# A change to a kernel

A Trainium2 kernel in raw Bass. Each change is traced through the code before it is run; then its result is given, and at the end why.

## The inputs

The reference program's inputs, by name, type and shape:

~~~text
L0_attn_x: float32 [8, 512, 256]
L0_attn_norm_w: float32 [256]
L0_attn_norm_b: float32 [256]
L0_attn_in_w: float32 [256, 1024]
L0_attn_in_b: float32 [1024]
L0_attn_conv_w: float32 [512, 4]
L0_attn_conv_b: float32 [512]
L0_attn_bc_w: float32 [512, 32]
L0_attn_bc_b: float32 [32]
L0_attn_dtr_w: float32 [512, 16]
L0_attn_dtr_b: float32 [16]
L0_attn_dt_w: float32 [16, 512]
L0_attn_dt_b: float32 [512]
L0_attn_out_w: float32 [512, 256]
L0_attn_out_b: float32 [256]
L0_ffn_wqkv: float32 [2, 256, 1536]
L0_ffn_q_scale: float32 [2, 64]
L0_ffn_k_scale: float32 [2, 64]
L0_ffn_wo: float32 [2, 512, 256]
L0_ffn_ln_g: float32 [2, 256]
L0_ffn_ln_b: float32 [2, 256]
L0_ffn_w1: float32 [2, 256, 1364]
L0_ffn_b1: float32 [2, 1364]
L0_ffn_w2: float32 [2, 682, 256]
L0_ffn_b2: float32 [2, 256]
L1_attn_Wq: float32 [256, 1024]
L1_attn_Wk: float32 [256, 1024]
L1_attn_Wv: float32 [256, 1024]
L1_attn_Wf: float32 [256, 1024]
L1_attn_Wb: float32 [256, 16]
L1_attn_A_log: float32 [16]
L1_attn_dt_bias: float32 [1024]
L1_attn_Wg: float32 [256, 1024]
L1_attn_bg: float32 [1024]
L1_attn_Wo: float32 [1024, 256]
L1_attn_norm_w: float32 [64]
L1_ffn_W1: float32 [1024, 256]
L1_ffn_W2: float32 [256, 1024]
L1_ffn_ln_g: float32 [256]
L1_ffn_ln_b: float32 [256]
L1_ffn_router_W: float32 [128, 256]
L1_ffn_router_b: float32 [128]
L1_ffn_raw_U: float32 [128, 256]
L1_ffn_raw_V: float32 [128, 256]
L1_ffn_gamma: float32 [1, 1, 256]
~~~

## The kernel

This version passes the check below. Parts that the changes do not touch are left out, as marked.

~~~python
from contextlib import ExitStack
import numpy as np
import concourse.bass as bass
from concourse import mybir
F32 = mybir.dt.float32
BF16 = mybir.dt.bfloat16
ACT = mybir.ActivationFunctionType
ALU = mybir.AluOpType
AX = mybir.AxisListType.X
P = 128
B, L, H = 8, 512, 256
NT = L // P
# ... lines 13 to 15 left out
INNER, NS, CONV, DTR = 512, 16, 4, 16
IC = INNER // P
DEPTH, NH, DH, WIN = 2, 8, 64, 128
FI = NH * DH
FC = FI // P
HID = int(H * 4 * 2 / 3)
UC = -(-HID // P)
LAST = HID - (UC - 1) * P
QK_SCALE = 8.0
LH, LD = 16, 64
KD = LH * LD
KC = KD // P
NB, FF, TOPK, TAU, UNIT_EPS = 128, 1024, 8, 10.0, 1e-6
FFC = FF // P
def shape_constants():
    half = np.arange(0, DH, 2, dtype=np.float32)
# ... lines 32 to 41 left out
    rope = np.stack([cos * scale * QK_SCALE, sin * scale * QK_SCALE, cos / scale, sin / scale])
    rope = rope.reshape(4, NT, P, DH).transpose(2, 0, 1, 3)
    i = np.arange(P)
    far = -3.0e38
    window = np.stack([np.where(i[None, :] >= i[:, None], 0.0, far), np.where(i[None, :] <= i[:, None], 0.0, far)], 1)
    after = (i[None, :] > i[:, None]).astype(np.float32)
# ... lines 48 to 59 left out
class Banks:
    def __init__(self, products, banks, filled, emptied):
        self.banks, self.filled_sem, self.emptied_sem = banks, filled, emptied
# ... lines 63 to 71 left out
    def claim(self, pe, key):
        before = self.place[key] - len(self.banks)
        if before >= 0:
            pe.wait_ge(self.emptied_sem[self.by[before]], self.nth[before])
        return self.bank(key)
    def filled(self, eng, key):
        eng.wait_ge(self.filled_sem, self.place[key] + 1)
        return self.bank(key)
    def emptied(self, eng, key):
        i = self.place[key]
        eng.wait_ge(self.emptied_sem[self.by[i]], self.nth[i])
class Chain:
    def __init__(self, eng, sem):
        self.eng, self.sem, self.count = eng, sem, 0
# ... lines 86 to 89 left out
def split3(ap, n):
    return ap.rearrange("p (a b) -> p a b", a=n)
def spread(column, shape):
    return column.unsqueeze(2).to_broadcast(shape)
def end_of_turn(eng, arrived, go):
    eng.drain().then_inc(arrived, 1)
    eng.wait_ge(go, 1)
    eng.sem_clear(go)
# ... lines 98 to 106 stand in the diff
    return [4 * (p // 2) + 2 * i + p % 2 for i in range(2)]
def block_products():
    out = [(("hT", 0, t), "act") for t in range(NT)]
    out += [(("q", 0, 0), "dve"), (("k", 0, 0), "dve"), (("v", 0, 0), "act")]
    for l in range(DEPTH):
# ... lines 112 to 118 stand in the diff
            out += [(("wo", l, t), "dve")]
        out += [(("nT", l, t), "act") for t in range(NT)]
        for f in range(UC):
            out += [(("gate", l, f), "act"), (("up", l, f), "dve")]
        if l + 1 < DEPTH:
# ... lines 124 to 138 left out
def stage_one(nc, w, mid, consts):
    with ExitStack() as ctx:
        def sb(name, shape, dt=F32):
            return ctx.enter_context(nc.sbuf_tensor("one_" + name, shape, dt))
        turn_sems = []
        def sem(name, per_turn=True):
            s = ctx.enter_context(nc.semaphore("one_" + name))
            if per_turn:
                turn_sems.append(s)
# ... lines 148 to 154 stand in the diff
        dt_w = sb("dt_w", [DTR, INNER])
        out_b = sb("out_b", [1, H])
        ones = sb("ones", [1, P])
        wqkv = sb("wqkv", [P, DEPTH, HC, 3 * FI])
        wo = sb("wo", [P, DEPTH, FC, H])
        w1 = sb("w1", [P, DEPTH, HC, 2 * HID])
# ... lines 161 to 169 left out
        rope = sb("rope", [P, DEPTH, 4, NT, DH])
# ... lines 171 to 175 left out
        xf = sb("xf", [P, NT, H])
        xs = sb("xs", [P, NT, H])
# ... lines 178 to 181 left out
        qT = sb("qT", [P, PAIRS, P])
        kT = sb("kT", [P, 2, PAIRS, P])
        sm = sb("sm", [P, PAIRS, 2, 2 * P])
        scales = sm[:, 0, 0, 0:2 * DEPTH * DH].rearrange("p (i l d) -> p i l d", i=2, l=DEPTH)
        hid = sb("hid", [P, UC * L])
# ... lines 187 to 192 stand in the diff
        stat = sb("stat", [P, NT, 6])
        mv = sb("mv", [P, NT, 2])
# ... lines 195 to 198 left out
        nmax = sb("nmax", [P, PAIRS, 2])
        rsum = sb("rsum", [P, PAIRS, 2])
# ... lines 201 to 218 left out
        FB = Banks(block_products(), [ps[:, i, :] for i in range(5)], sem("blk_filled"),
                   {"act": sem("blk_act_emptied"), "dve": sem("blk_dve_emptied")})
        MB = Banks(ssm_products(), [ps[:, 5 + i, :] for i in range(3)], sem("ssm_filled"),
                   {"act": sem("ssm_act_emptied"), "dve": sem("ssm_dve_emptied")})
        x_loaded = sem("x_loaded")
        stored = sem("stored")
        shifted = [[sem(f"shifted_{l}_{t}") for t in range(NT)] for l in range(DEPTH)]
        x_again = sem("x_again")
# ... lines 227 to 232 left out
        sq_ready = sem("sq_ready")
        ssq_ready = sem("ssq_ready")
# ... lines 235 to 241 stand in the diff
        xa_ready = sem("xa_ready")
        pre_ready = sem("pre_ready")
# ... lines 244 to 252 left out
        gated_ready = sem("gated_ready")
        def const(name):
# ... lines 255 to 261 stand in the diff
            (bcr_w[:, :, 64:64 + DTR], w["L0_attn_dtr_w"].rearrange("(c p) n -> p c n", p=P)),
            (dt_w[:], w["L0_attn_dt_w"]), (out_b[:], w["L0_attn_out_b"].unsqueeze(0)),
            (conv_w[:], w["L0_attn_conv_w"].rearrange("(c p) k -> p c k", p=P)),
            (small_b[0:NS, :], w["L0_attn_bc_b"][0:NS].unsqueeze(1)),
            (small_b[32:32 + NS, :], w["L0_attn_bc_b"][NS:2 * NS].unsqueeze(1)),
            (small_b[64:64 + DTR, :], w["L0_attn_dtr_b"].unsqueeze(1)),
# ... lines 268 to 293 left out
        def _(sp):
            with nc.allow_non_contiguous_dma(reason="per-feature vectors as columns, once"):
                for dst, src in weight_loads:
                    sp.dma_start(dst, src).then_inc(wload, 16)
            with sp.Fori(0, B) as b:
                sp.dma_start(xs[:], x_rows[bass.ds(b, 1)].squeeze(0)).then_inc(x_loaded, 16)
                for l in range(DEPTH):
                    for t in range(NT):
                        FB.emptied(sp, ("wo", l, t))
                        if l == 0 and t == 0:
                            MB.filled(sp, ("zT", HC - 1))
                        sp.dma_start(xs[:, t, 0:P], xf[:, t, 0:P]).then_inc(shifted[l][t], 16)
                        sp.dma_start(xs[1:P, t, P:H], xf[0:P - 1, t, P:H]).then_inc(shifted[l][t], 16)
                        before = xf[P - 1:P, t - 1, P:H] if t else zero_row
                        sp.dma_start(xs[0:1, t, P:H], before).then_inc(shifted[l][t], 16)
# ... lines 309 to 315 stand in the diff
                for s in turn_sems:
                    sp.sem_clear(s)
                for e in go:
                    sp.sem_inc(go[e], 1)
        @block.tensor
        def _(pe):
            def mm(out, lhsT, rhs, first, last):
                return pe.matmul(out, lhsT, rhs, start=first, stop=last)
            def close(product, banks):
                product.then_inc(banks.filled_sem, 1)
# ... lines 326 to 336 left out
            def ssm_project(name, first_chunk):
                for f in range(IC):
                    bank = MB.claim(pe, (name, f))
                    at = (first_chunk + f) * P
                    for c in range(HC):
                        last = mm(bank, in_w[:, c, at:at + P], zT[:, c, :], c == 0, c == HC - 1)
                    close(last, MB)
            def ssm_rows():
                pe.wait_ge(xa_ready, IC)
                bank = MB.claim(pe, ("BCR",))
                for c in range(IC):
                    last = mm(bank[0:64 + DTR, :], bcr_w[:, c, :], xa[:, c, :], c == 0, c == IC - 1)
                close(last, MB)
            def ssm_rates():
                MB.emptied(pe, ("BCR",))
                for c in range(IC):
                    bank = MB.claim(pe, ("dt", c))
                    close(mm(bank, dt_w[:, c * P:(c + 1) * P], bcr[:, 2, :], True, True), MB)
            def ssm_mean():
                bank = MB.claim(pe, ("mean",))
                pe.wait_ge(dt_ready, IC)
                for c in range(IC):
                    last = mm(bank[0:NS, :], mean_w[:], dt[:, c, :], c == 0, c == IC - 1)
                close(last, MB)
            def ssm_row(place):
                if place not in ROW_AT:
                    return
                n = ROW_AT[place]
                if n == 0:
                    pe.wait_ge(bc_split, 1)
                pick = pick3[:, n:n + 1].to_broadcast([64 + NS, P])
                for i, name in enumerate(("Brow", "Crow")):
                    bank = MB.claim(pe, (name, n))
                    close(mm(bank, pick, bc3[:, i, :], True, True), MB)
# ... lines 371 to 385 left out
            def turn_qk(l, t):
                g = l * NT + t
                for i, name in enumerate(("qT", "kT")):
                    pe.wait_ge(qk_ready, 2 * g + i + 1)
                    turn(FB, (name, l, t), lambda p: qk[:, i, p * P:(p + 1) * P], PAIRS)
            def scores(l, t):
                g = l * NT + t
                FB.emptied(pe, ("kT", l, t))
                if t == 0:
# ... lines 395 to 408 stand in the diff
                for p in range(PAIRS):
                    bank = FB.claim(pe, ("pT", l, t, p)).rearrange("p (h k q) -> p h k q", h=2, k=2)
                    pe.wait_ge(p_ready, g * PAIRS + p + 1)
                    for h in range(2):
                        for k in range(0 if t else 1, 2):
                            last = pe.transpose(bank[:, h, k, :], sm[:, p, h, k * P:(k + 1) * P], ident)
                    close(last, FB)
            def attend(l, t):
# ... lines 417 to 420 left out
                for h in range(NH):
                    rows = slice(h % 2 * DH, (h % 2 + 1) * DH)
# ... lines 423 to 453 left out
            def ssm_out():
                pe.wait_ge(gated_ready, IC)
                for i in range(NT // 2):
                    bank = MB.claim(pe, ("ssm", i))
                    for t in (2 * i, 2 * i + 1):
                        out = bank[:, (t % 2) * H:(t % 2 + 1) * H]
                        for c in range(IC):
                            mm(out, y[:, c, t * P:(t + 1) * P], out_w[:, c, :], c == 0, False)
                        last = mm(out, ones[:], out_b[:], False, True)
                    close(last, MB)
            pe.wait_ge(wload, 16 * len(weight_loads))
            pe.wait_ge(setup, 1)
            with pe.Fori(0, B):
# ... lines 467 to 470 left out
                for l in range(DEPTH):
                    turn_qk(l, 0)
                    for t in range(NT):
                        scores(l, t)
                        ssm_row((l, t, 0))
                        if t + 1 < NT:
                            project(l, t + 1, "qkv")
                        if (l, t) == (0, 0):
                            ssm_project("z", IC)
                        turn_p(l, t)
                        if (l, t) == (0, 0):
                            ssm_rows()
                        ssm_row((l, t, 1))
                        attend(l, t)
                        if (l, t) == (0, 0):
                            ssm_rates()
                        if t + 1 < NT:
                            turn_qk(l, t + 1)
                        attend_out(l, t)
                        if (l, t) == (0, 0):
# ... lines 491 to 502 stand in the diff
                        ffn_down(l, 0)
# ... lines 504 to 507 left out
                        ffn_down(l, 3)
                        project(n, 0, "v")
                        for t in range(1, NT):
                            features(n, t)
# ... lines 512 to 517 stand in the diff
            def run(out, src, func, **kw):
                return nc.scalar.activation(out, src, func, **kw)
            def free(instruction, banks):
                instruction.then_inc(banks.emptied_sem["act"], 1)
            def ssm_inputs():
                for c in range(HC):
                    free(run(zT[:, c, :], MB.filled(act, ("zT", c)), ACT.Identity,
                             scale=cols["norm_w"][:, c:c + 1], bias=cols["norm_b"][:, c:c + 1]), MB)
                for f in range(IC):
                    free(run(xb[:, f, CONV - 1:], MB.filled(act, ("xb", f)), ACT.Identity,
                             bias=cols["in_b"][:, f:f + 1]), MB)
            def ssm_silus():
                for f in range(IC):
                    act.wait_ge(conv_ready, (CONV - 1) * IC + f + 1)
                    run(xa[:, f, :], y[:, f, :], ACT.Silu).then_inc(xa_ready, 1)
                for f in range(IC):
                    free(run(xb[:, f, CONV - 1:], MB.filled(act, ("z", f)), ACT.Silu,
                             bias=cols["in_b"][:, IC + f:IC + f + 1]), MB)
            def ssm_rows():
                bank = MB.filled(act, ("BCR",))
                for i in range(3):
                    last = run(bcr[:, i, :], bank[32 * i:32 * i + NS, :], ACT.Identity,
                               bias=small_b[32 * i:32 * i + NS, :])
                free(last, MB)
            def ssm_rates():
                for c in range(IC):
                    MB.emptied(act, ("dt", c))
                    run(dt[:, c, :], dt[:, c, :], ACT.Exp).then_inc(e_ready, 1)
                for c in range(IC):
                    act.wait_ge(e_ready, c + 1)
                    run(dt[:, c, :], dt[:, c, :], ACT.Ln, bias=one[:]).then_inc(sp_ready, 1)
            def take_row(place):
                if place not in ROW_AT:
                    return
                n = ROW_AT[place]
                src = MB.filled(act, ("Brow", n))
                if n >= 2:
                    act.wait_ge(bx_ready, IC * (n - 1))
                free(run(brow[:, n % 2, :], src, ACT.Copy), MB)
            def decays(place, half=None):
                if place not in ROW_AT:
                    return
                n = ROW_AT[place]
                for c in range(IC) if half is None else range(2 * half, 2 * half + 2):
                    i = n * IC + c
                    if i == 0:
                        act.wait_ge(dt_ready, IC)
                    if i >= 4:
                        act.wait_ge(scanned, i - 3)
                    run(decay[:, i % 4, :], dt[:, c, :], ACT.Exp, scale=-(n + 1.0)).then_inc(decay_ready, 1)
# ... lines 568 to 570 left out
            def square(l, t, i):
# ... lines 572 to 577 left out
                run(sq, bank, ACT.Square).then_inc(sq_ready, 1)
            def values(l, t):
                free(run(vv[:, (l * NT + t) % 3, :], FB.filled(act, ("v", l, t)), ACT.Copy), FB)
            def turned_qk(l, t):
                for key, dst in ((("qT", l, t), qT[:]), (("kT", l, t), kT[:, (l * NT + t) % 2])):
                    free(run(dst, split3(FB.filled(act, key), PAIRS), ACT.Copy), FB)
            def attention(l, t):
                g = l * NT + t
# ... lines 586 to 595 stand in the diff
                    first, last = score_heads(p)
                    free(run(pT[:, first:last + 1:2, k:2, :], src[:, :, k:2, :], ACT.Copy), FB)
                decays((l, t, 0))
                for p in range(PAIRS):
# ... lines 600 to 606 left out
                take(1)
                if t + 1 < NT:
                    square(l, t + 1, 1)
                take(2)
                take(3)
                if (l, t) == (0, 0):
                    ssm_rows()
                take_row((l, t, 1))
                decays((l, t, 1), 0)
                free(run(oT[:], split3(FB.filled(act, ("oT", l, t)), FC), ACT.Copy), FB)
                decays((l, t, 1), 1)
                if (l, t) == (0, 0):
                    ssm_rates()
                if t + 1 < NT:
                    turned_qk(l, t + 1)
            def ffn_features(l, t):
                src = FB.filled(act, ("nT", l, t))
                for c in range(HC):
                    at = l * HC + c
                    last = run(hT_write[:, c, t * P:(t + 1) * P], src[:, c * P:(c + 1) * P], ACT.Identity,
                               scale=cols["ln_g"][:, at:at + 1], bias=cols["ln_b"][:, at:at + 1])
                free(last, FB)
            def ffn_gates(l):
# ... lines 630 to 638 stand in the diff
                    free(run(gl[0:m, f % 2, :], src[0:m, :], ACT.Gelu, bias=cols["b1"][0:m, at:at + 1]), FB)
            act.wait_ge(wload, 16 * len(weight_loads))
            act.wait_ge(setup, 1)
            with act.Fori(0, B):
                for t in range(NT):
                    features(0, t)
                square(0, 0, 0)
                square(0, 0, 1)
                values(0, 0)
                ssm_inputs()
                turned_qk(0, 0)
                ssm_silus()
                for l in range(DEPTH):
                    for t in range(NT):
                        attention(l, t)
                    for t in range(NT - 1):
                        ffn_features(l, t)
                    ffn_features(l, NT - 1)
                    ffn_gates(l)
                    if l + 1 < DEPTH:
                        n = l + 1
                        features(n, 0)
                        square(n, 0, 0)
                        square(n, 0, 1)
                        values(n, 0)
                        for t in range(1, NT):
                            features(n, t)
                        turned_qk(n, 0)
                end_of_turn(act, arrived, go["act"])
        @block.vector
        def _(dve):
            chain = Chain(dve, dve_chain)
            norms = [0]
            def tt(out, a, b, op):
                return nc.vector.tensor_tensor(out, a, b, op)
            def norm(src, dst, signal, tiles=range(NT)):
# ... lines 675 to 680 left out
                chain(last)
                nc.vector.tensor_scalar(var[:, cut], mv[:, cut, 1], LN_EPS, None, ALU.add).then_inc(var_ready, 1)
                norms[0] += 1
                dve.wait_ge(rstd_ready, norms[0])
                for t in tiles:
                    nc.vector.tensor_scalar(dst[:, t, :], src[:, t, :], mv[:, t, 0:1], rstd[:, t:t + 1],
                                            ALU.subtract, ALU.mult).then_inc(signal, 1)
            def convolve():
                for k in range(CONV):
                    for f in range(IC):
                        if k == 0:
                            MB.emptied(dve, ("xb", f))
                            ins = nc.vector.tensor_scalar(y[:, f, :], xb[:, f, 0:L], conv_w[:, f, 0:1],
                                                          cols["conv_b"][:, f:f + 1], ALU.mult, ALU.add)
                        else:
                            dve.wait_ge(conv_ready, (k - 1) * IC + f + 1)
                            ins = nc.vector.scalar_tensor_tensor(
                                out=y[:, f, :], in0=xb[:, f, k:k + L], scalar=conv_w[:, f, k:k + 1],
                                in1=y[:, f, :], op0=ALU.mult, op1=ALU.add)
                        ins.then_inc(conv_ready, 1)
            def rate_inputs():
                for c in range(IC):
                    nc.vector.tensor_scalar(dt[:, c, :], MB.filled(dve, ("dt", c)), cols["dt_b"][:, c:c + 1],
                                            20.0, ALU.add, ALU.min).then_inc(MB.emptied_sem["dve"], 1)
            def clip_rates():
                for c in range(IC):
                    dve.wait_ge(sp_ready, c + 1)
                    nc.vector.tensor_scalar(dt[:, c, :], dt[:, c, :], 0.001, 0.1, ALU.max, ALU.min)\
                        .then_inc(dt_ready, 1)
            def split_rows():
                MB.emptied(dve, ("BCR",))
                tt(bcr[:, 0, :], bcr[:, 0, :], MB.filled(dve, ("mean",))[0:NS, :], ALU.mult)\
                    .then_inc(MB.emptied_sem["dve"], 1)
                MB.emptied(dve, ("mean",))
                rows = bcr[:, 0:2, :]
                chain(nc.vector.tensor_copy(bc3[0:NS], rows))
                chain(tt(left, rows, bc3[0:NS], ALU.subtract))
                chain(nc.vector.tensor_copy(rounded, left))
                nc.vector.tensor_copy(bc3[32:32 + NS], rounded)
                tt(bc3[64:64 + NS], left, rounded, ALU.subtract).then_inc(bc_split, 1)
            def scans(place, halves=(0, 1)):
                if place not in ROW_AT:
                    return
                for half in halves:
# ... lines 725 to 732 left out
                    for i in pair:
# ... lines 734 to 738 left out
                        ins.then_inc(MB.emptied_sem["dve"] if c == IC - 1 else hc_ready, 1)
            def rotate(l, t):
                g = l * NT + t
                for i, name in enumerate("qk"):
# ... lines 743 to 749 left out
                    rows = qk[:, i, :].rearrange("p (h d) -> p h d", h=NH)
                    dve.wait_ge(sq_ready, 2 * g + i + 1)
                    tt(rows, heads, cos, ALU.mult)
                    tt(turned.rearrange("p (h s d) -> p h s d", h=NH, s=2), swapped, sin, ALU.mult)\
                        .then_inc(FB.emptied_sem["dve"], 1)
# ... lines 755 to 758 left out
            def normalize(l, t):
                g = l * NT + t
                for i in range(2):
                    rows = qk[:, i, :].rearrange("p (h d) -> p h d", h=NH)
                    dve.wait_ge(rnorm_ready, 2 * g + i + 1)
                    tt(rows, rows, spread(rnorm[:, i, :], [P, NH, DH]), ALU.mult).then_inc(qk_ready, 1)
            def attention(l, t):
                g = l * NT + t
# ... lines 767 to 781 stand in the diff
                if t + 1 < NT:
                    rotate(l, t + 1)
                scans((l, t, 0), (0,))
                if t + 1 < NT:
                    normalize(l, t + 1)
# ... lines 787 to 796 stand in the diff
                    split_rows()
            def add_rows(key, t):
                tt(xf[:, t, :], xf[:, t, :], FB.filled(dve, key)[:, 0:H], ALU.add)\
                    .then_inc(FB.emptied_sem["dve"], 1)
            def ffn_norm(l, tiles):
                for t in tiles:
                    dve.wait_ge(shifted[l][t], 16 * 3)
                norm(xs, xs, n_ready, tiles)
            def hidden(l, f):
                m = P if f < UC - 1 else LAST
                at = 2 * l * UC + f
                bank = FB.filled(dve, ("up", l, f))
                FB.emptied(dve, ("gate", l, f))
                nc.vector.scalar_tensor_tensor(
                    out=u[0:m, f, :], in0=bank[0:m, :], scalar=cols["b1"][0:m, at:at + 1],
                    in1=gl[0:m, f % 2, :], op0=ALU.add, op1=ALU.mult).then_inc(FB.emptied_sem["dve"], 1)
# ... lines 813 to 818 stand in the diff
            dve.memset(hT[:], 0.0)
            dve.memset(hid[32:64, (UC - 1) * L:UC * L], 1.0)
# ... lines 821 to 826 left out
            dve.memset(ones[:], 1.0)
            dve.memset(one[:], 1.0)
# ... lines 829 to 834 stand in the diff
            for l in range(DEPTH):
                for i in range(2):
                    s = scales[:, i, l, :]
                    flip = split3(s, 2)[:, ::-1, :]
                    tt(rope[:, l, 2 * i], table[:, 2 * i], s.unsqueeze(1).to_broadcast([P, NT, DH]), ALU.mult)
# ... lines 840 to 844 left out
            with dve.Fori(0, B):
                chain.count = norms[0] = 0
                dve.wait_ge(x_loaded, 16)
                norm(xs, xf, xn_ready)
                dve.wait_ge(xn_ready, NT)
                norm(xf, xs, zn_ready)
                rotate(0, 0)
                normalize(0, 0)
                convolve()
                for l in range(DEPTH):
# ... lines 855 to 867 stand in the diff
                        rotate(1, 0)
# ... lines 869 to 883 stand in the diff
            norms, tiles = [0], [0]
            def inverse_roots(first=0, last=NT):
                norms[0] += 1
                pool.wait_ge(var_ready, norms[0])
                nc.gpsimd.tensor_tensor(rstd[:, first:last], var[:, first:last], neghalf[:, first:last], ALU.pow)\
                    .then_inc(rstd_ready, 1)
# ... lines 890 to 911 left out
            def sums(j):
                for i in (2 * j, 2 * j + 1):
# ... lines 914 to 919 left out
                    nc.gpsimd.tensor_tensor(y[:, c, :], y[:, c, :], st[:, i % 4, :], ALU.add).then_inc(y_added, 1)
            def row_inputs(place, half):
                if place in ROW_AT:
                    inputs(2 * ROW_AT[place] + half)
            def row_sums(place, half):
                if place in ROW_AT:
                    sums(2 * ROW_AT[place] + half)
            pool.wait_ge(setup, 1)
            with pool.Fori(0, B):
# ... lines 929 to 932 left out
                for l in range(DEPTH):
                    for t in range(NT):
# ... lines 935 to 938 left out
                        row_sums((l, t, 0), 0)
                        row_inputs((l, t, 1), 0)
                        row_sums((l, t, 0), 1)
                        if t == NT - 1:
                            inverse_roots(0, NT - 1)
# ... lines 944 to 963 stand in the diff
def score_quad(j):
    return [2 * (QUAD * (j // 2) + i) + j % 2 for i in range(QUAD)]
# ... lines 966 to 984 left out
def stage_two(nc, w, mid, result, consts):
    with ExitStack() as ctx:
        def sb(name, shape, dt=F32):
            return ctx.enter_context(nc.sbuf_tensor("two_" + name, shape, dt))
        turn_sems = []
        def sem(name, per_turn=True):
            s = ctx.enter_context(nc.semaphore("two_" + name))
            if per_turn:
                turn_sems.append(s)
            return s
# ... lines 995 to 997 left out
        ident_sb = sb("ident", [P, P])
        def const(name):
            a, n = CONST_AT[name]
            return cst[:, a - first:a - first + n]
        ident = ident_sb[:]
        wk, wv, wf, wg, wq = [sb("w" + n, [P, HC, KD]) for n in "kvfgq"]
        wb = sb("wb", [P, HC, LH])
        wo = sb("wo", [P, KC, H])
# ... lines 1006 to 1031 left out
        rows = big[0:1].rearrange("p c t -> p (c t)")[:, 0:2 * KD + NB]
# ... lines 1033 to 1047 left out
        kT = sb("kT", [P, KC, P])
        qd = sb("qd", [P, KC, P])
        sm = sb("sm", [P, LH, P])
# ... lines 1051 to 1065 left out
        BK = Banks(mixer_products(), [ps[:, i, :] for i in range(8)], sem("filled"),
                   {"act": sem("act_emptied"), "dve": sem("dve_emptied")})
# ... lines 1068 to 1109 left out
        for half in range(2):
# ... lines 1111 to 1119 left out
        def _(sp):
            with nc.allow_non_contiguous_dma(reason="per-feature vectors as columns, once"):
                for dst, src in weight_loads:
                    sp.dma_start(dst, src).then_inc(wload, 16)
            with sp.Fori(0, B) as b:
                sp.dma_start(xi[:], mid_rows[bass.ds(b, 1)].squeeze(0)).then_inc(x_loaded, 16)
                for t in range(NT):
                    BK.emptied(sp, ("y", t))
                    sp.dma_start(out_rows[bass.ds(b, 1)].squeeze(0)[:, t, :], xi[:, t, :]).then_inc(stored, 16)
                sp.wait_ge(stored, 16 * NT)
                sp.wait_ge(arrived, 4)
                for s in turn_sems:
                    sp.sem_clear(s)
                for e in go:
                    sp.sem_inc(go[e], 1)
        @block.tensor
        def _(pe):
            def mm(out, lhsT, rhs, first, last):
                return pe.matmul(out, lhsT, rhs, start=first, stop=last)
# ... lines 1139 to 1272 left out
        def _(act):
            def run(out, src, func, **kw):
                return nc.scalar.activation(out, src, func, **kw)
            def take(dst, key, func, **kw):
# ... lines 1277 to 1279 left out
                run(dst, src, func, **kw).then_inc(BK.emptied_sem["act"], 1)
# ... lines 1281 to 1293 left out
            run(squares, ubasis[:], ACT.Square, accum_out=unit[:, 0:1]).then_inc(prep["act"], 1)
            act.wait_ge(prep["act"], 1)
            run(squares, vbasis[:], ACT.Square, accum_out=unit[:, 1:2]).then_inc(prep["act"], 1)
            run(rate[:], rate[:], ACT.Exp).then_inc(prep["act"], 1)
# ... lines 1298 to 1303 left out
            run(decay_all[:], rate[:, LH:], ACT.Exp, scale=float(P)).then_inc(prep["act"], 1)
            act.wait_ge(prep["dve"], 4)
            act.wait_ge(prep["pool"], 2)
            with act.Fori(0, B):
# ... lines 1308 to 1315 left out
                run(alpha, r[:], ACT.Exp).then_inc(er_ready, 1)
                act.wait_ge(er_ready, 1)
                run(alpha, alpha, ACT.Ln, bias=one[:]).then_inc(alpha_ready, 1)
                act.wait_ge(mass_ready, 1)
                run(mass[:, 1, :], mass[:, 0, :], ACT.Tanh).then_inc(tanh_ready, 1)
# ... lines 1321 to 1344 left out
        def _(dve):
            chain = Chain(dve, dve_chain)
            norms = [0]
            def tt(out, a, b, op):
                return nc.vector.tensor_tensor(out, a, b, op)
            def by_head(ap):
                return ap.rearrange("p (h d) -> p h d", d=LD)
            def norm(src, dst, signal):
# ... lines 1353 to 1358 left out
                nc.vector.tensor_scalar(var[:], mv[:, :, 1], LN_EPS, None, ALU.add).then_inc(var_ready, 1)
# ... lines 1360 to 1364 left out
            def route():
                nc.vector.tensor_scalar(r[:], split3(BK.filled(dve, ("r",)), NT), -TAU, TAU, ALU.max, ALU.min)\
                    .then_inc(BK.emptied_sem["dve"], 1)
# ... lines 1368 to 1378 left out
                nc.vector.reduce_sum(mass[:, 0, :], alpha, AX).then_inc(mass_ready, 1)
# ... lines 1380 to 1382 left out
                tt(rest, split3(BK.filled(dve, ("hl",)), NT), alpha, ALU.mult)\
                    .then_inc(BK.emptied_sem["dve"], 1)
# ... lines 1385 to 1388 left out
            def add_result(t):
                tt(xi[:, t, :], xi[:, t, :], BK.filled(dve, ("y", t))[:, 0:H], ALU.add)\
                    .then_inc(BK.emptied_sem["dve"], 1)
            def output_sums(t):
                dve.wait_ge(osq_ready, t + 1)
                nc.vector.reduce_sum(on[:], by_head(sqs[:]), AX).then_inc(osum_ready, 1)
# ... lines 1395 to 1426 left out
            with dve.Fori(0, B):
# ... lines 1428 to 1433 left out
                nc.vector.tensor_scalar(qnorm[:].rearrange("p t h -> p (t h)"), BK.filled(dve, ("nq",))[:, 0:NT * LH],
                                        1e-24, None, ALU.max).then_inc(BK.emptied_sem["dve"], 1)
                for t in range(NT):
# ... lines 1437 to 1441 left out
                    nc.vector.reduce_sum(kn[:], by_head(sqs[:]), AX).then_inc(ksum_ready, 1)
                    for j in range(LH // QUAD):
# ... lines 1444 to 1447 left out
                        tt(sm[:, first:last + 1:2, :], bank, decay_s[:, first:last + 1:2, :], ALU.mult)\
                            .then_inc(BK.emptied_sem["dve"], 1)
# ... lines 1450 to 1459 left out
                    for i in range(2):
                        out = by_head(o[:])[:, i:LH:2, :]
                        tt(out, by_head(BK.filled(dve, ("o", t, i))), by_head(g[:])[:, i:LH:2, :], ALU.mult)\
                            .then_inc(BK.emptied_sem["dve"], 1)
                    if t + 1 < NT:
                        if t:
                            chain(tt(state[:], state[:], spread(decay_all[:], [P, LH // 2, LD]), ALU.mult))
                        for i in range(2):
# ... lines 1468 to 1475 left out
                            ins.then_inc(BK.emptied_sem["dve"], 1)
# ... lines 1477 to 1481 left out
        def _(pool):
            steps = Chain(pool, pool_chain)
            norms = [0]
            def tt(out, a, b, op):
                return nc.gpsimd.tensor_tensor(out, a, b, op)
            def by_head(ap):
                return ap.rearrange("p (h d) -> p h d", d=LD)
            def inverse_roots():
                norms[0] += 1
                pool.wait_ge(var_ready, norms[0])
                tt(rstd[:], var[:], neghalf[:, 0:NT], ALU.pow).then_inc(rstd_ready, 1)
# ... lines 1493 to 1566 left out
~~~

## The check

Each version is built for the chip and then run in the instruction-level simulator with its race detector on. The run must end, and the outputs must be finite and agree with the reference within bounds. A version can fail by a data race, a semaphore race, a deadlock, NaN or inf, wrong values, a read of memory that it has not written, or a refusal by the build. The simulator fills memory that was never written with NaN and refuses most reads of bytes that still belong to an earlier tile.

## Change 1, to the kernel above

~~~diff
--- before.py
+++ after.py
@@ -98,9 +98,9 @@
 ATT = [(l, t) for l in range(DEPTH) for t in range(NT)]
 PAIRS = FC
 STEPS = [(n, c) for n in range(NS) for c in range(IC)]
-FFN_ROWS = 3
-PLACES = [(0, t, i) for t in range(1, NT) for i in range(2)] + [("ffn", i) for i in range(FFN_ROWS)] \
-    + [(1, t, i) for t in range(NT) for i in range(2)][:-1]
+FFN_ROWS = (3, 2)
+PLACES = [(0, t, i) for t in range(1, NT) for i in range(2)] + [("ffn", 0, i) for i in range(FFN_ROWS[0])] \
+    + [(1, t, 0) for t in range(NT)] + [(1, NT - 1, 1)] + [("ffn", 1, i) for i in range(FFN_ROWS[1])]
 ROW_AT = {place: n for n, place in enumerate(PLACES)}
 assert len(PLACES) == NS
 def score_heads(p):
@@ -112,7 +112,7 @@
         out += [(("qT", l, 0), "act"), (("kT", l, 0), "act")]
         for t in range(NT):
             ahead = t + 1 < NT
-            out += [(("s", l, t, p), "dve") for p in range(PAIRS)]
+            out += [(("s", l, t, p), "act") for p in range(PAIRS)]
             out += [(("q", l, t + 1), "dve"), (("k", l, t + 1), "dve"), (("v", l, t + 1), "act")] if ahead else []
             out += [(("pT", l, t, p), "act") for p in range(PAIRS)] + [(("oT", l, t), "act")]
             out += [(("qT", l, t + 1), "act"), (("kT", l, t + 1), "act")] if ahead else []
@@ -148,7 +148,8 @@
             return s
         ps = ctx.enter_context(nc.psum_tensor("one_ps", [P, 8, 512], F32))
         ident = sb("ident", [P, P])[:]
-        window = sb("window", [P, 2 * P])
+        window = sb("window", [P, 2 * P], BF16)
+        ident_bf = sb("ident_bf", [P, P], BF16)
         in_w = sb("in_w", [P, HC, 2 * INNER])
         out_w = sb("out_w", [P, IC, H])
         bcr_w = sb("bcr_w", [P, IC, 64 + DTR])
@@ -187,6 +188,7 @@
         pT = hid[:, 0:NH * 2 * P].rearrange("p (h k q) -> p h k q", h=NH, k=2)
         u = hid[:, :].rearrange("p (f t) -> p f t", f=UC)
         rope_table = hid[:, 0:4 * NT * DH]
+        window_table = hid[:, 4 * NT * DH:4 * NT * DH + 2 * P]
         scratch = sb("scratch", [P, 2, L])
         sq, turned, gl = scratch[:, 0, :], scratch[:, 1, :], scratch
         oT = sb("oT", [P, FC, P])
@@ -235,7 +237,6 @@
         rnorm_ready = sem("rnorm_ready")
         qk_ready = sem("qk_ready")
         smax_ready = sem("smax_ready")
-        e_sums_ready = sem("e_sums_ready")
         p_ready = sem("p_ready")
         n_ready = sem("n_ready")
         conv_ready = sem("conv_ready")
@@ -255,7 +256,7 @@
             a, n = CONST_AT[name]
             return consts[:, a:a + n]
         weight_loads = [
-            (ident, const("ident")), (window[:], const("window")), (rope_table, const("rope")), (in_w[:], w["L0_attn_in_w"].rearrange("(c p) n -> p c n", p=P)),
+            (ident, const("ident")), (window_table, const("window")), (rope_table, const("rope")), (in_w[:], w["L0_attn_in_w"].rearrange("(c p) n -> p c n", p=P)),
             (out_w[:], w["L0_attn_out_w"].rearrange("(c p) n -> p c n", p=P)),
             (bcr_w[:, :, 0:NS], w["L0_attn_bc_w"][:, 0:NS].rearrange("(c p) n -> p c n", p=P)),
             (bcr_w[:, :, 32:32 + NS], w["L0_attn_bc_w"][:, NS:2 * NS].rearrange("(c p) n -> p c n", p=P)),
@@ -309,7 +310,7 @@
                 FB.filled(sp, ("nT", DEPTH - 1, NT - 1))
                 sp.dma_start(xs[:], x_rows[bass.ds(b, 1)].squeeze(0)).then_inc(x_again, 16)
                 for t in range(NT):
-                    FB.emptied(sp, ("down", DEPTH - 1, t))
+                    MB.emptied(sp, ("ssm", t // 2))
                     sp.dma_start(mid_rows[bass.ds(b, 1)].squeeze(0)[:, t, :], xf[:, t, :]).then_inc(stored, 16)
                 sp.wait_ge(stored, 16 * NT)
                 sp.wait_ge(arrived, 4)
@@ -395,14 +396,18 @@
                     FB.emptied(pe, ("qT", l, t))
                 for p in range(0, PAIRS, 2):
                     banks = [split3(FB.claim(pe, ("s", l, t, p + i)), 2) for i in range(2)]
+                    lo = 0 if t else P
+                    for bank in banks:
+                        mm(bank[:, :, lo:], ident_bf[:],
+                           window[:, lo:].unsqueeze(1).to_broadcast([P, 2, 2 * P - lo]), True, False)
                     for h in range(2):
                         for k in range(0 if t else 1, 2):
                             for i in range(2):
                                 head = score_heads(p + i)[h]
                                 rows = slice(i * DH, (i + 1) * DH)
                                 last = mm(banks[i][:, h, k * P:(k + 1) * P], qT[rows, head // 2, :],
-                                          kT[rows, (g + k - 1) % 2, head // 2, :], True, True)
-                                if h == 1 and k == 1:
+                                          kT[rows, (g + k - 1) % 2, head // 2, :], False, (h, k) == (1, 1))
+                                if (h, k) == (1, 1):
                                     close(last, FB)
             def turn_p(l, t):
                 g = l * NT + t
@@ -491,12 +496,10 @@
                             ssm_mean()
                     for t in range(NT - 1):
                         ffn_in(l, t)
-                    if l:
-                        ssm_out()
                     ffn_in(l, NT - 1)
                     for f in range(UC):
-                        if l == 0 and f % 2 == 0:
-                            ssm_row(("ffn", f // 2))
+                        if f % 2 == 0:
+                            ssm_row(("ffn", l, f // 2))
                         ffn_hidden(l, f)
                     if l + 1 < DEPTH:
                         n = l + 1
@@ -512,6 +515,7 @@
                     else:
                         for t in range(NT):
                             ffn_down(l, t)
+                        ssm_out()
                 end_of_turn(pe, arrived, go["pe"])
         @block.scalar
         def _(act):
@@ -586,10 +590,13 @@
                 lo = 0 if t else P
                 def exps(p):
                     act.wait_ge(smax_ready, g * PAIRS + p + 1)
+                    bank = split3(FB.filled(act, ("s", l, t, p)), 2)
+                    if g:
+                        FB.filled(act, ("pT",) + ATT[g - 1] + (p,))
                     for h in range(2):
-                        s = sm[:, p, h, lo:2 * P]
-                        last = run(s, s, ACT.Exp, bias=nmax[:, p, h:h + 1], accum_out=rsum[:, p, h:h + 1])
-                    last.then_inc(e_sums_ready, 1)
+                        last = run(sm[:, p, h, lo:2 * P], bank[:, h, lo:], ACT.Exp, bias=nmax[:, p, h:h + 1],
+                                   accum_out=rsum[:, p, h:h + 1])
+                    free(last, FB)
                 def take(p):
                     src = FB.filled(act, ("pT", l, t, p)).rearrange("p (h k q) -> p h k q", h=2, k=2)
                     k = 0 if t else 1
@@ -630,9 +637,9 @@
                 for f in range(UC):
                     m = P if f < UC - 1 else LAST
                     at = (2 * l + 1) * UC + f
-                    if l == 0 and f % 2 == 0:
-                        take_row(("ffn", f // 2))
-                        decays(("ffn", f // 2))
+                    if f % 2 == 0:
+                        take_row(("ffn", l, f // 2))
+                        decays(("ffn", l, f // 2))
                     src = FB.filled(act, ("gate", l, f))
                     if f >= 2:
                         FB.emptied(act, ("up", l, f - 2))
@@ -767,15 +774,10 @@
                 lo = 0 if t else P
                 for p in range(PAIRS):
                     bank = split3(FB.filled(dve, ("s", l, t, p)), 2)
-                    if g:
-                        FB.filled(dve, ("pT",) + ATT[g - 1] + (p,))
-                    s = sm[:, p, :, lo:2 * P]
-                    tt(s, bank[:, :, lo:2 * P], window[:, lo:2 * P].unsqueeze(1)
-                       .to_broadcast([P, 2, 2 * P - lo]), ALU.add).then_inc(FB.emptied_sem["dve"], 1)
+                    nc.vector.tensor_reduce(nmax[:, p, :], bank[:, :, lo:], AX, ALU.max, negate=True)\
+                        .then_inc(smax_ready, 1)
+                for p in range(PAIRS):
                     FB.emptied(dve, ("s", l, t, p))
-                    nc.vector.tensor_reduce(nmax[:, p, :], s, AX, ALU.max, negate=True).then_inc(smax_ready, 1)
-                for p in range(PAIRS):
-                    dve.wait_ge(e_sums_ready, g * PAIRS + p + 1)
                     chain(nc.vector.reciprocal(rsum[:, p, :], rsum[:, p, :]))
                     s = sm[:, p, :, lo:2 * P]
                     tt(s, s, spread(rsum[:, p, :], [P, 2, 2 * P - lo]), ALU.mult).then_inc(p_ready, 1)
@@ -787,10 +789,12 @@
                 scans((l, t, 0), (1,))
                 if t == NT - 1:
                     ffn_norm(l, range(NT - 1))
+                    add_rows(("wo", l, t), t)
                 scans((l, t, 1), (0,))
                 if (l, t) == (0, 0):
                     rate_inputs()
-                add_rows(("wo", l, t), t)
+                if t < NT - 1:
+                    add_rows(("wo", l, t), t)
                 scans((l, t, 1), (1,))
                 if (l, t) == (0, 0):
                     clip_rates()
@@ -813,6 +817,7 @@
             def add_ssm():
                 for i in range(NT // 2):
                     pair = slice(2 * i, 2 * i + 2)
+                    FB.emptied(dve, ("down", DEPTH - 1, 2 * i + 1))
                     tt(xf[:, pair, :], xf[:, pair, :], split3(MB.filled(dve, ("ssm", i)), 2), ALU.add)\
                         .then_inc(MB.emptied_sem["dve"], 1)
             dve.memset(xb[:], 0.0)
@@ -829,6 +834,8 @@
             dve.memset(neghalf[:], -0.5)
             dve.memset(mean_w[:], 1.0 / INNER)
             dve.wait_ge(wload, 16 * len(weight_loads))
+            nc.vector.tensor_copy(window[:], window_table)
+            nc.vector.tensor_copy(ident_bf[:], ident)
             for i in range(3):
                 nc.vector.tensor_copy(pick3[32 * i:32 * i + NS, :], ident[0:NS, 0:NS])
             table = rope_table.rearrange("p (k t d) -> p k t d", k=4, t=NT)
@@ -855,13 +862,16 @@
                     for t in range(NT):
                         attention(l, t)
                     ffn_norm(l, range(NT - 1, NT))
+                    for f in range(UC):
+                        if f % 2 == 0:
+                            scans(("ffn", l, f // 2), (0,))
+                        hidden(l, f)
+                        if f % 2 == 0:
+                            scans(("ffn", l, f // 2), (1,))
+                        if l and f == 3:
+                            dve.wait_ge(x_again, 16)
+                            chain(tt(xf[:], xf[:], xs[:], ALU.add))
                     if l == 0:
-                        for f in range(UC):
-                            if f % 2 == 0:
-                                scans(("ffn", f // 2), (0,))
-                            hidden(l, f)
-                            if f % 2 == 0:
-                                scans(("ffn", f // 2), (1,))
                         add_rows(("down", l, 0), 0)
                         add_rows(("down", l, 1), 1)
                         add_rows(("down", l, 2), 2)
@@ -869,15 +879,9 @@
                         add_rows(("down", l, 3), 3)
                         normalize(1, 0)
                     else:
-                        add_ssm()
-                        for f in range(UC):
-                            hidden(l, f)
-                            if f == 3:
-                                dve.wait_ge(x_again, 16)
-                                MB.emptied(dve, ("ssm", NT // 2 - 1))
-                                chain(tt(xf[:], xf[:], xs[:], ALU.add))
                         for t in range(NT):
                             add_rows(("down", l, t), t)
+                        add_ssm()
                 end_of_turn(dve, arrived, go["dve"])
         @block.gpsimd
         def _(pool):
@@ -944,20 +948,19 @@
                         row_inputs((l, t, 1), 1)
                         row_sums((l, t, 1), 0)
                         row_sums((l, t, 1), 1)
+                    inverse_roots(NT - 1, NT)
+                    for i in range(FFN_ROWS[l]):
+                        for half in range(2):
+                            row_inputs(("ffn", l, i), half)
+                        for half in range(2):
+                            row_sums(("ffn", l, i), half)
                     if l == 0:
-                        inverse_roots(NT - 1, NT)
-                        for i in range(FFN_ROWS):
-                            for half in range(2):
-                                row_inputs(("ffn", i), half)
-                            for half in range(2):
-                                row_sums(("ffn", i), half)
                         inverse_norms(NT)
                 pool.wait_ge(y_added, (NS - 1) * IC)
                 for f in range(IC):
                     MB.emptied(pool, ("z", f))
                     nc.gpsimd.tensor_tensor(y[:, f, :], y[:, f, :], xb[:, f, CONV - 1:], ALU.mult)\
                         .then_inc(gated_ready, 1)
-                inverse_roots(NT - 1, NT)
                 end_of_turn(pool, arrived, go["pool"])
 QUAD = 4
 HALF = KD // 2
~~~

### Trace

1. The hunks in order.
 - `FFN_ROWS` becomes (3, 2). `PLACES` takes keys `("ffn", l, i)`, and layer 1 loses three `(1, t, 1)` places.
 - `block_products`: banks `s` are emptied by "act".
 - `window` becomes BF16, `ident_bf` is new, and `window_table` is columns 1024:1280 of `hid`.
 - `e_sums_ready` is dropped. The window load goes to `window_table`.
 - SP stores wait for `MB.emptied(sp, ("ssm", t // 2))`.
 - `scores`: a mask product opens each bank, and the scores accumulate onto it.
 - PE: `ssm_out` moves after the last `ffn_down`, and ffn rows run in both layers.
 - ACT: `exps` reads PSUM, writes `sm` and frees `s`. `ffn_gates` takes rows in both layers.
 - DVE: maxima come from PSUM, the `wo` add at t=3 is earlier, `add_ssm` waits for `down` and runs last, two setup copies are new, and the ffn loop is common.
 - Pool: the ffn rows and the second `inverse_roots` are common to both layers.

2. Row count: 6 + 3 + 4 + 1 + 2 = 16 = NS. Numbers: (0,1,0)..(0,3,1) = 0..5, ffn 0 = 6..8, (1,t,0) = 9..12, (1,3,1) = 13, ffn 1 = 14, 15. Execution meets them in that order on PE, ACT, DVE and Pool. For l=1, f=4 the key `("ffn", 1, 2)` is absent; `ssm_row`, `take_row`, `decays` and `scans` all return on `if place not in ROW_AT`. Pool loops `range(FFN_ROWS[l])`, which is two.

3. Are the window bytes ready and safe? `hid` has 6*512 = 3072 columns. The rope table takes 0:1024 and the window table 1024:1280. The visible memset touches 2560:3072 only. DVE waits for all `wload` before `tensor_copy(window[:], window_table)`. PE and ACT wait for `setup`. The increment of `setup` stands in lines left out; the `pick3` copies depend on it in the same way, so the printed lines leave no contradiction. ACT writes `pT` over those columns only after `setup`. SBUF: `window` shrinks by 512 bytes and `ident_bf` adds 256, so space falls.

4. Is the mask product legal and right? The stationary operand is bf16 [128,128] and the moving one bf16 [128,2,256] through a zero step, 512 columns, or 256 at t=0. Output is one 2 KiB bank, fp32. Identity transposed times window gives window[query, key], the orientation of the former add. The value -3.0e38 lies inside bf16 range, and its products with 0 are zeros, so no inf arises. Zero plus a score leaves the score; -3e38 plus a score stays finite, and Exp gives 0. The diagonal is allowed, so each row maximum is a real score.

5. Do the written-bits hold? The mask has start=True and sets bits on columns lo:, in both h halves. The Trainium skill's PSUM page says a matmul without `first_mm` adds where the bit is set. Score products use start=False at columns k*128, k from 1 at t=0, all inside the masked area. No second start=True hits the bank in between. The stop flag appears only on (1,1), and that page says it has no effect.

6. Row tiles: the mask uses 128 rows, while scores use rows 0:64 into bank i=0 and 64:128 into bank i=1. Is one bank met by two row tiles at once? Each bank gets only one 64-row tile. The full-array mask shares rows with either tile and is issued earlier; the tensor engine page says MATMULs start and complete in program order. `ssm_out` already follows 128-row products with a one-row product into the same bank.

7. Score bank handover. DVE reads bank p after `filled`, then increments `smax_ready`. ACT waits g*4+p+1, reads the bank and frees it on the h=1 activation. Thus an empty `s` bank implies the DVE read finished, so PE's claim is safe, and DVE and ACT are never both on bank p. `emptied` counts need ACT to free in product order: s0..s3, v, pT0..3, oT, qT, kT. The calls of `exps` and `values` are in lines 600 to 606, left out. The loop `for p in range(PAIRS):` precedes them and `take(1)` follows them, which suits that order, but it cannot be shown.

8. `sm`, `nmax`, `rsum` across g. ACT overwrites `sm[p]` after the previous `pT` for p is filled, and that follows `p_ready`, so DVE's use of `rsum` is over too. DVE rewrites `nmax[p]` after it waited at g-1 for `FB.emptied(dve, ("s", l, t, p))`, which follows ACT's read. The same wait orders `reciprocal` behind both accumulations.

9. Could attention deadlock? Five FB banks: k(t+1) needs s0 empty, v needs s1, pT0 needs s2. ACT frees them after DVE's maxima, with no need of the projections. `decays((l,t,0))` needs row n-1 scanned, and DVE issued that in the previous stage. No cycle shows.

10. The early `add_rows(("wo", l, 3), 3)` now stands before `scans((l,3,1),(0,))`. `wo` needs oT copied by ACT, and ACT first does `decays((l,3,1), 0)`. For n=13 that is i=52, 53, waiting scanned 49 and 50, which are row 12's, issued before. `decays(..., 1)` comes after oT. PE's Brow 13 reuses the bank of Crow 11 (three banks), already scanned. The dve order q, k, `wo` is kept. This closes for l=0 too, n=5 needing 17, 18 and Crow 3.

11. Layer 1 ffn. Row 14: ACT waits scanned 53..56, and rows up to 13 give 56. Row 15 at f=2 waits up to 60; DVE runs row 14's second half after `hidden(1, 0)`, whose gate ACT has already issued. Pool takes `inverse_roots(3, 4)` before row 14, matching `ffn_norm` before the DVE loop. Norm calls total six on DVE; Pool has two per layer plus the initial ones in left-out lines, unchanged in number.

12. At f=3 `xf += xs` lost its `MB.emptied` wait. Are earlier `xf` writes complete? `ffn_norm` waited `shifted[1][3]` at 48, and SP issued those after `wo` was emptied; likewise for t=0..2. The DMA reads of `xf` are covered by the same waits. The `chain` orders later adds.

13. The tail. PE's `ssm_out` waits `gated_ready`, and Pool reaches it once row 15 is scanned. Bank ssm 0 follows Crow 14, ssm 1 follows Brow 15. DVE adds the four `down`, waits `("down", 1, 2i+1)`, then adds the pair; ssm is the last use of the dve semaphore if `ssm_products`, left out, lists it last. SP stores tile t after `ssm` t//2 is emptied, so xf is final.

14. No fault has been found. The riskiest new access is ACT reading the score bank beside DVE's reduction, closed by `act.wait_ge(smax_ready, g * PAIRS + p + 1)`. What remains open is the left-out ACT call order and aliases in hidden buffers. The forecast is a pass.

Verdict before the run: it passes the check (chance of passing: 85 in 100).

### Result

The version deadlocked.

~~~text
DeadlockException: Deadlock detected!
simulate(): machine quiescent with 64 timeline(s) still parked — deadlock:
  core 0 I-108: parked on SemWait { wait: SyncWait { sync_type: semaphore, id: 110, ant_name: Some("one_blk_dve_emptied"), wait_mode: sem_ge_imm, wait_value: Some(5), wait_reg: None }, receive_overhead_ns: 0 }
  core 0 I-1339: parked on SemWait { wait: SyncWait { sync_type: semaphore, id: 111, ant_name: Some("one_ssm_filled"), wait_mode: sem_ge_imm, wait_value: Some(7), wait_reg: None }, receive_overhead_ns: 8 }
  core 0 I-2070: parked on SemWait { wait: SyncWait { sync_type: semaphore, id: 109, ant_name: Some("one_blk_act_emptied"), wait_mode: sem_ge_imm, wait_value: Some(8), wait_reg: None }, receive_overhead_ns: 7 }
[cut]
~~~

## Trying a fix

The message is cut; three waits show. `one_ssm_filled` >= 7 is likely ACT's: two `zT` and four `xb` products go first, so 7 is `("z", 0)`, awaited in `ssm_silus()`, before `attention(0, 0)`. PE issues `z` only after `project(l, t + 1, "qkv")`. There `k(0, 1)`, product 14 of five banks, claims the bank of product 9, `s(0, 0, 0)`. The change made "act" empty it, as ACT's eighth free: `one_blk_act_emptied` >= 8, which DVE awaits too before its reciprocal. ACT frees it only in `exps`, behind `ssm_silus()`, so PE and ACT wait on each other. `one_blk_dve_emptied` >= 5 is SP waiting for `wo(0, 0)`, a follower. A repair must issue `z` before PE needs a score bank back. Reordering PE leaves ACT's order and both product lists alone.

~~~diff
--- before.py
+++ after.py
@@ -479,8 +479,8 @@
                         scores(l, t)
                         ssm_row((l, t, 0))
+                        if (l, t) == (0, 0):
+                            ssm_project("z", IC)
                         if t + 1 < NT:
                             project(l, t + 1, "qkv")
-                        if (l, t) == (0, 0):
-                            ssm_project("z", IC)
                         turn_p(l, t)
                         if (l, t) == (0, 0):
~~~

`z` 0 to 2 claim the banks of `xb` 1 to 3, which ACT freed in `ssm_inputs()`; `z` 3 follows ACT's free of `z` 0, which needs only the convolution. ACT then reaches `exps`, and `k(0, 1)` gets its bank. FB and MB are separate lists, so their counts stay. The remaining risk is a fault hidden behind this early stop: the left-out call order of `exps` and `values`, or the new tail. A pass is likely. Chance of passing: 82 in 100.

The patched version passed the check.

The run confirms that issuing `z` before the t=1 projections cures the deadlock; the patched version was not run on a chip. In PE's queue `q(0, 1)` now stands behind `z` 3, which waits for ACT's release of `z` 0, behind the convolution. "A repair must issue `z` before PE needs a score bank back" is false: ACT's `z` silus could instead move behind its first two score releases, since `k(0, 1)` claims the bank of `s(0, 0, 0)` and `v(0, 1)` that of `s(0, 0, 1)`, both before PE issues `z`. The product order of `MB` stands in lines left out; here it is inferred from ACT's printed calls, and the awaited count of 7 fits it.

## Why change 1 failed

The deciding rule is from the printed `Banks.claim`: a product waits until the one that used its bank before it is emptied, by whichever engine the list names. In the passing kernel DVE freed the score banks, and it needed nothing from ACT later than `turned_qk(0, 0)`, which stands before `ssm_silus()`. By the code's waits and the Trainium skill's page on debugging hangs (unsatisfiable semaphore waits), a chip would hang too (not run).

The trace in hindsight. Step 9 went wrong. It held that ACT frees the score banks "with no need of the projections", then wrote "No cycle shows". It assumed ACT was already inside `attention(0, 0)` and did not walk ACT's queue from the top of the `Fori` body. The printed lines there are `turned_qk(0, 0)`, `ssm_silus()`, then `attention(l, t)`. Set beside PE's `scores(l, t)`, `project(l, t + 1, "qkv")`, `ssm_project("z", IC)`, with the five-bank count, they give the cycle before any run.

Step 7 has the same gap: it looked at the order of ACT's releases, but not at whether ACT could reach the first score release. Step 14 then named the meeting of ACT and DVE on a score bank as the riskiest access, which the `smax_ready` wait does order. The count of 16 rows in step 2 and the waits of rows 13 to 15 in steps 10 and 11 agree with the code. The patched version leaves those lines as they were and passes.

To carry over. When the release of a ring's banks moves to another engine, list everything that engine waits for before each such release, and check that each item can be produced without passing the claim that needs that release.
